# A change to a kernel

A Trainium2 kernel in raw Bass. Each change is traced through the code before it is run; then its result is given, and at the end why.

## The inputs

The reference program's inputs, by name, type and shape:

~~~text
x: float32 [64, 32, 128]
cond_1024: float32 [64, 128]
L0_cond_Wx: float32 [128, 128]
L0_cond_Wh: float32 [128, 128]
L0_cond_b: float32 [128]
L0_ffn_ws1: float32 [128, 128]
L0_ffn_bs1: float32 [128]
L0_ffn_ws2: float32 [128, 128]
L0_ffn_bs2: float32 [128]
L0_ffn_We1: float32 [31, 128, 128]
L0_ffn_Be1: float32 [31, 128]
L0_ffn_We2: float32 [31, 128, 128]
L0_ffn_Be2: float32 [31, 128]
L0_ffn_Wr: float32 [128, 31]
L0_ffn_br: float32 [31]
L1_cond_gate_w: float32 [384, 4]
L1_cond_gate_b: float32 [4]
L1_cond_time_w: float32 [128, 8]
L1_cond_time_b: float32 [8]
L1_cond_ew1: float32 [4, 128, 512]
L1_cond_eb1: float32 [4, 512]
L1_cond_ew2: float32 [4, 512, 128]
L1_cond_eb2: float32 [4, 128]
L1_cond_sw1: float32 [128, 512]
L1_cond_sb1: float32 [512]
L1_cond_sw2: float32 [512, 128]
L1_cond_sb2: float32 [128]
L1_ffn_gate_w: float32 [8, 128]
L1_ffn_w1: float32 [8, 128, 512]
L1_ffn_b1: float32 [8, 512]
L1_ffn_w2: float32 [8, 512, 128]
L1_ffn_b2: float32 [8, 128]
~~~

## The kernel

This version passes the check below. Parts that the changes do not touch are left out, as marked.

~~~python
from contextlib import ExitStack
import concourse.bass as bass
from concourse import mybir
ACT = mybir.ActivationFunctionType
ALU = mybir.AluOpType
AX = mybir.AxisListType.X
F32 = mybir.dt.float32
F32R = mybir.dt.float32r
BF16 = mybir.dt.bfloat16
I32 = mybir.dt.int32
U32 = mybir.dt.uint32
B, T, D = 64, 32, 128
NT = B * T
P = 128
TILES = NT // P
C0 = 512
J0 = NT // C0
C1 = 1024
E0, K0 = 31, 3
N0 = E0 + 1
# ... lines 21 to 30 left out
R_BC = R_B0 + N0
# ... lines 32 to 36 left out
SQ = 3
T0 = 4 * SQ
# ... lines 39 to 47 left out
DENSE = [(0, q) for q in range(J0)] + [(e, SQ) for e in range(1, N0)]
N_ITEMS0 = len(DENSE)
NA = 15
N_A = J0 + NA
LAG0 = 3
NG0 = 5
ORDER = [0, SQ] + list(range(1, SQ))
N_BLK = N0 // 4
Q1 = NT // C0
SEEN = {0: (0, NT), 1: (0, NT), 2: None, 3: (T_HEAD * B, NT), 4: (0, NT)}
def y_bank(u):
    return (0, SQ)[u] if u < 2 else (u + 1) % 2
def columns(e, q):
    a, b = q * C0, (q + 1) * C0
# ... lines 62 to 70 left out
UNITS = [(0, q, 0, C0) for q in ORDER]
for _q in range(Q1):
    UNITS += [(_e, _q) + columns(_e, _q) for _e in range(1, NC_) if columns(_e, _q)]
UNITS[-2:] = [u[:2] + half for half in ((0, C0 // 2), (C0 // 2, C0)) for u in UNITS[-2:]]
# ... lines 75 to 89 left out
ROW = D + 1 + EF
TS = 256
STATIC = EF
DYN = NT * KF // TS - 1
NTAU = STATIC + DYN
RANKS = NT
N_PIECE = RANKS // P
AWAY = 1 << 20
XR = 16
KB = 1024
WR = 4
def build(nc, x, cond, Wx, Wh, rb, ws1, bs1, ws2, bs2, We1, Be1, We2, Be2, Wr, br,
          cgw, cgb, ctw, ctb, ew1, eb1, ew2, eb2, sw1, sb1, sw2, sb2, fgw, fw1, fb1, fw2, fb2, out):
    ctx = ExitStack()
    with ctx:
        TOP = 207 * KB
        base = (nc.sbuf_base + 63) // 64 * 64
        ctx.enter_context(nc.sbuf_tensor("arena", [P, TOP // 4], F32))
        def at(name, offset, shape, dt):
            return nc.alloc_sbuf_tensor_at(name, shape, dt, offset=base + offset)
        free = [190 * KB + 896]
        def sb(name, shape, dt):
            size = 1
            for n in shape[1:]:
                size *= n
            size *= 2 if dt == BF16 else 4
            t = at(name, free[0], shape, dt)
            free[0] += (size + 31) // 32 * 32
            assert free[0] <= TOP, (name, free[0])
            return t
        def sem(name):
            return ctx.enter_context(nc.semaphore(name))
        x_f = at("x_f", 0, [P, NT], F32)
        xrow_a = at("xrow_a", 96 * KB, [P, XR, 2, ROW], F32)
        xrow_b = at("xrow_b", 8 * KB, [P, NTAU - XR, 2, ROW], F32)
        h_f = at("h_f", 8 * KB, [P, NT], F32)
        c_f = at("c_f", 8 * KB, [P, NT], F32)
        w1d = at("w1d", 74 * KB, [P, 2, 2, H], F32R)
        in_hi = at("in_hi", 16 * KB, [P, NT], F32R)
        in_lo = at("in_lo", 24 * KB, [P, NT], F32R)
# ... lines 130 to 136 stand in the diff
        rawf_a = at("rawf_a", 64 * KB, [P, 2, H], F32)
        rawf_b = at("rawf_b", 84 * KB, [P, 2, H], F32)
        yg = at("yg", 109 * KB, [P, 2, C0], F32)
        g0a = at("g0a", 64 * KB, [P, 2, NG0, C0], F32)
        g0c = at("g0c", 8 * KB, [P, 2, 2, C0], F32)
        wc1 = at("wc1", 64 * KB, [P, NC_, 2, H], F32R)
        wc2 = at("wc2", 84 * KB, [P, NC_, 2, H], F32R)
        rawc1 = at("rawc1", 64 * KB, [P, NC_, 2, H], F32)
        rawc2 = at("rawc2", 84 * KB, [P, NC_, 2, H], F32)
        b2diag = at("b2diag", 0, [P, TILES, D], F32)
        xtok = at("xtok", 114 * KB, [P, 2, 4, D], F32)
        hid0 = at("hid0", 109 * KB, [P, 3, C0], F32)
        yg0 = at("yg0", 129 * KB, [P, 3, C0], F32)
        hid = at("hid", 118 * KB, [P, 4, C0], F32)
        hid_hi = at("hid_hi", 126 * KB, [P, RING, C0], F32R)
        hid_lo = at("hid_lo", 138 * KB, [P, RING, C0], F32R)
        wf1 = at("wf1", 150 * KB, [P, EF, 2, H], F32R)
        gates_T = at("gates_T", 167 * KB, [GW, NT], F32)
        stage0 = at("stage0", 84 * KB, [P, T0, D], F32)
        xr_a = at("xr_a", 16 * KB, [P, XR0 // 2, 2, D], F32)
        xr_b = at("xr_b", 24 * KB, [P, XR0 // 2, 2, D], F32)
        yr = at("yr", 167 * KB, [P, 4, 2, D], F32)
        hr = at("hr", 171 * KB, [P, 3, TR], F32)
        xs0 = at("xs0", 175 * KB, [P, 3, TR], F32)
        w1d0 = at("w1d0", 187 * KB, [P, 2, D], F32)
        zero0 = at("zero0", 189 * KB, [P, 2, D], F32)
        ygat = at("ygat", 168 * KB, [P, T0, K0, D], F32)
        ysb = at("ysb", 82 * KB, [P, 3, 2, D], F32)
        bsb = at("bsb", 85 * KB, [P, 2, 2, D], F32)
        o2 = at("o2", 88 * KB, [P, TILES, D], F32)
        obias = at("obias", 88 * KB, [P, TILES, D], F32)
        o1 = at("o1", 16 * KB, [P, TILES, D], F32)
        empty9 = at("empty9", 104 * KB, [P, S1, ROW], F32)
        nat = at("nat", 182 * KB, [P, TILES, D], F32)
        stage = at("stage", 182 * KB, [P, TILES, ROW], F32)
        R0 = 90 * KB
        gates = at("gates", R0, [P, TILES, GW], F32)
        g_r1 = at("g_r1", R0 + 2 * KB, [P, TILES, GW], F32)
        ex = at("ex", R0 + 4 * KB, [P, TILES, GW], F32)
        taken = at("taken", R0 + 6 * KB, [P, TILES, GW], BF16)
        lg0 = at("lg0", R0 + 7 * KB, [P, TILES, E0 + 9], F32)
        left = at("left", R0 + 9 * KB + 512, [P, TILES, E0 + 9], F32)
        top8 = at("top8", R0 + 12 * KB, [P, TILES, 8], F32)
        take8 = at("take8", R0 + 12 * KB + 512, [P, TILES, 8], F32)
# ... lines 181 to 191 left out
        wx = sb("wx", [D, D], F32)
        wh = sb("wh", [D, D], F32)
        rb_c = sb("rb_c", [P, 1], F32)
        wr = sb("wr", [D, E0], F32)
        br_b = sb("br_b", [P, E0], F32)
        be2 = sb("be2", [GW, D], F32)
        cond_n = sb("cond_n", [B, D], F32)
# ... lines 199 to 276 left out
        ps = ctx.enter_context(nc.psum_tensor("ps", [P, 8, 512], F32))
        bank = lambda n: ps[:, n, :]
        gt_d = nc.dram_tensor("gt_d", (GW, C0), F32, kind="Internal").ap()
        xd = nc.dram_tensor("xd", (ROWS0, D), F32, kind="Internal").ap()
        yd = nc.dram_tensor("yd", (NT0 * TR, D), F32, kind="Internal").ap()
        disp = nc.dram_tensor("disp", (RANKS * S1, ROW), F32, kind="Internal").ap()
        out2 = nc.dram_tensor("out2_d", (NT, D), F32, kind="Internal").ap()
# ... lines 284 to 288 left out
        s_rnnw = sem("s_rnnw")
        s_rt = sem("s_rt")
        s_small = sem("s_small")
        s_w0 = sem("s_w0")
        s_w0b = sem("s_w0b")
        s_wc = sem("s_wc")
        s_wc2 = sem("s_wc2")
        s_b2 = sem("s_b2")
        s_gd = sem("s_gd")
        s_g0a = [sem(f"s_g0a{p}") for p in range(2)]
        s_yst = [sem(f"s_yst{k}") for k in range(4)]
        s_fill = sem("s_fill")
        s_base = [sem(f"s_base{p}") for p in range(2)]
        s_disp = sem("s_disp")
        s_ld = [sem(f"s_ld{k}") for k in range(NTAU)]
        s_w1d = [sem(f"s_w1d{k}") for k in range(2)]
        s_sa = [sem(f"s_sa{k}") for k in range(2)]
        s_gath = s_sa + [s_disp]
        s_o2 = sem("s_o2")
        s_sum = sem("s_sum")
        s_fin = sem("s_fin")
        s_base2 = sem("s_base2")
        s_zero = sem("s_zero")
        s_id = sem("s_id")
        s_const = sem("s_const")
        s_pk = sem("s_pk")
        s_away = sem("s_away")
        s_condp = sem("s_condp")
        s_cond = sem("s_cond")
        s_xp = sem("s_xp")
        s_xt = sem("s_xt")
        s_rowp = sem("s_rowp")
        s_cols = sem("s_cols")
        s_silue = sem("s_silue")
        s_silu = sem("s_silu")
        s_modp = sem("s_modp")
# ... lines 325 to 332 stand in the diff
        s_shift = sem("s_shift")
        s_ex = sem("s_ex")
        s_gates = sem("s_gates")
# ... lines 336 to 343 stand in the diff
        s_w1d0 = sem("s_w1dz")
        s_thi = sem("s_thi")
        s_ty = sem("s_ty")
        s_yo = sem("s_yo")
        s_g3 = sem("s_g3")
        s_sum0 = sem("s_sum0")
        s_back = sem("s_back")
        s_z0 = sem("s_z0")
        s_hid0 = sem("s_hid0")
        s_hg0 = sem("s_hg0")
        s_y0 = sem("s_y0")
        s_x1 = sem("s_x1")
        s_x1hi = sem("s_x1hi")
        s_x1lo = sem("s_x1lo")
        s_wcl = sem("s_wcl")
        s_full = sem("s_full")
        s_hid = sem("s_hid")
        s_hia = sem("s_hia")
        s_hiv = sem("s_hiv")
        s_lo = sem("s_lo")
        s_y = sem("s_y")
        s_ev = sem("s_ev")
        s_c = sem("s_c")
        s_xtp = sem("s_xtp")
        s_xte = sem("s_xte")
        s_agg = sem("s_agg")
        s_lac = sem("s_lac")
        s_la = sem("s_la")
        s_shc = sem("s_shc")
        s_exc = sem("s_exc")
        s_gc = sem("s_gc")
        s_gcp = sem("s_gcp")
        s_gcT = sem("s_gcT")
        s_wfl = sem("s_wfl")
        s_b2z = sem("s_b2z")
        s_gexp = sem("s_gexp")
# ... lines 380 to 412 left out
        def z_bank(n):
            return 4 + (n if n < N_A else n - N_A) % 4
# ... lines 415 to 420 left out
        def dense_gate(n):
            k = n - J0
            if n < N_A:
                return g0a[:, k // NG0 % 2, k % NG0, :]
            return g0c[:, (k - NA) // 2 % 2, (k - NA) % 2, :]
# ... lines 426 to 451 left out
        def _(sp):
# ... lines 453 to 463 left out
            small = [(rows[R_B0:R_B0 + 1, :], bs1.unsqueeze(0)), (rows[R_B0 + 1:R_BC, :], Be1),
# ... lines 465 to 469 left out
                     (be2[0:E0, :], Be2), (be2[E0:N0, :], bs2.unsqueeze(0)),
# ... lines 471 to 475 left out
            half = N0 // 2
            for raw, routed, shared, landed in ((raw1, We1, ws1, s_w0), (raw2, We2, ws2, s_w0b)):
                sp.dma_start(raw[:, 0, :], shared).then_inc(landed, 16)
                sp.dma_start(raw[:, 1:half, :], routed[0:half - 1].rearrange("e k f -> k e f")).then_inc(landed, 16)
                sp.dma_start(raw[:, half:N0, :], routed[half - 1:E0].rearrange("e k f -> k e f")).then_inc(landed, 16)
# ... lines 481 to 490 left out
            def gates_c(k):
                a, b = NA + 2 * k, min(NA + 2 * k + 2, E0)
                sp.dma_start(g0c[:, k % 2, 0:b - a, :].rearrange("p e t -> p (e t)"),
# ... lines 494 to 497 left out
            sp.dma_start(gt_d, gates_T[:, SQ * C0:NT]).then_inc(s_gd, 16)
# ... lines 499 to 512 left out
            sp.wait_ge(s_z0, J0)
# ... lines 514 to 522 left out
            for t in range(NT0):
# ... lines 524 to 531 left out
                if t == 24:
                    sp.wait_ge(s_g3, SQ)
# ... lines 534 to 604 left out
        def _(pool):
# ... lines 606 to 612 left out
            G.memset(gates[:, :, E0:N0], 1.0).then_inc(s_const, 1)
# ... lines 614 to 633 left out
            G.memset(empty9[:, :, D:D + 1].bitcast(I32), AWAY).then_inc(s_away, 1)
# ... lines 635 to 645 left out
            def residual(q):
                cut = slice(q * C0, (q + 1) * C0)
                G.tensor_tensor(x_f[:, cut], x_f[:, cut], h_f[:, cut], ALU.add).then_inc(s_res, 1)
            pool.wait_ge(s_h, 9)
            residual(0)
            for q in range(SQ):
                scatter0(q)
            for q in range(1, 4):
                if q < SQ:
# ... lines 655 to 659 left out
            pool.wait_ge(s_w0, 48)
            for j in range(DYN0):
# ... lines 662 to 665 left out
                G.tensor_copy(w1d0[:, j % 2, :], raw1[:, bass.ds(expert_of0[j], 1), :].rearrange("p e f -> p (e f)")
# ... lines 667 to 670 left out
            pool.wait_ge(s_idx, SQ + 1)
# ... lines 672 to 677 left out
            pool.wait_ge(s_back, SQ)
            for s in range(2):
                link(G.iota(stage[64 * s:64 * s + 64, :, D].bitcast(I32), pattern=[[2, TILES]], base=s,
# ... lines 681 to 693 left out
            def send(most, ready):
                n = sent
                while n < len(to_send) and n < sent + most and to_send[n][0] < ready:
# ... lines 697 to 699 left out
                    if n == 0 or to_send[n - 1][0] != g:
                        pool.wait_ge(s_idx, SQ + 1 + g + 1)
                        pool.wait_ge(s_ctk, g + 1)
                        pool.wait_ge(s_row, g + 1)
                    scatter(g, i, k)
                    n += 1
                return n
            for u in range(NU):
                if u == Q1 + 1:
                    biases()
                sent = send(2 if u < NU - 4 else 3, sum(1 for g in range(NG) if ENDS[g] + 4 <= u))
            sent = send(len(to_send), NG)
            for t in range(NTAU):
                pool.wait_ge(s_yev, 2 * t + 2)
                if t == 0:
                    for k in range(2):
                        pool.wait_ge(s_base[k], 64)
                if t == 1:
                    pool.wait_ge(s_base2, 16 * 8)
                if t >= 2:
                    added(pool, t - 2)
                for a in range(2):
                    G.indirect_dma_start(
                        out=(out_rows, out2)[t % 2],
                        out_offset=bass.IndirectOffsetOnAxis(ap=xrow(t)[:, a, D:D + 1].bitcast(U32), axis=0),
                        in_=ysb[:, t % 3, a, :], in_offset=None, bounds_check=NT - 1, oob_is_err=False,
                        compute_op=ALU.add).then_inc(s_sa[t % 2], 16)
            added(pool, NTAU - 1)
            added(pool, NTAU - 2)
        @block.scalar
        def _(act):
            A = nc.scalar
            act.dma_start(wx[:], Wx).then_inc(s_rnnw, 16)
            act.dma_start(rb_c[:], rb.unsqueeze(1)).then_inc(s_rnnw, 16)
            act.wait_ge(s_cond, 2)
            nc.scalar.activation(silu_e[:], cond2[:], ACT.Exp, scale=-1.0).then_inc(s_silue, 1)
# ... lines 736 to 750 stand in the diff
                A.activation(h_f[:, t * B:(t + 1) * B], ps[:, t % 2, 0:B], ACT.Tanh,
                             bias=rb_c[:, 0:1]).then_inc(s_h, 1)
# ... lines 753 to 761 stand in the diff
                e, q = DENSE[n]
                act.wait_ge(s_z0, n + 1)
                if n >= 3:
                    if n - 3 < J0:
                        act.wait_ge(s_y0, n - 2)
                    else:
                        act.wait_ge(s_hg0, n - 2 - J0)
                A.activation(hid0[:, n % 3, :], bank(z_bank(n)), ACT.Gelu,
                             bias=cols[:, R_B0 + e:R_B0 + e + 1]).then_inc(s_hid0, 1)
            for n in range(N_A):
                item0(n)
            def wc_high(k):
                w, raw, e = (wc1, rawc1, k) if k < NC_ else (wc2, rawc2, k - NC_)
                if k < NC_:
                    act.wait_ge(s_wc, 32)
                else:
                    act.wait_ge(s_wc2, 16 * NC_)
                A.activation(w[:, e, 0, :], raw[:, e, 1, :], ACT.Copy).then_inc(s_wch, 1)
            for t in range(NT0):
                act.wait_ge(s_m1, t + 1)
                if t < E0:
                    bias = cols[:, R_B0 + 1 + t:R_B0 + 2 + t]
                else:
                    act.wait_ge(s_w1d0, 2 * (t - E0) + 2)
                    bias = b1d0[:, (t - E0) % 2:(t - E0) % 2 + 1]
                if t >= 3:
                    act.wait_ge(s_ty, t - 2)
                A.activation(hr[:, t % 3, :], bank(6 + t % 2)[:, 0:TR], ACT.Gelu, bias=bias).then_inc(s_thi, 1)
                if t in WC_AT:
                    wc_high(WC_AT.index(t))
            for n in range(N_A, N_ITEMS0):
                item0(n)
            def x1_hi(k):
                q = ORDER[k]
                cut = slice(q * C0, (q + 1) * C0)
                act.wait_ge(s_x1, SQ + k + 1)
                A.activation(in_hi[:, cut], x_f[:, cut], ACT.Copy).then_inc(s_x1hi, 1)
            x1_hi(0)
            x1_hi(1)
            def tokens_out(g):
                i, n, _ = GROUPS[g]
                act.wait_ge(s_ctp, g + 1)
                A.activation(stage[:, i:i + n, 0:D], bank(3)[:, 0:n * D].rearrange("p (i d) -> p i d", d=D),
                             ACT.Copy).then_inc(s_ctk, 1)
            for u in range(NU):
                e, q, lo, hi = UNITS[u]
                for f in range(FC):
                    n = FC * u + f
                    src = bank(4 + n % 4)[:, lo:hi]
# ... lines 811 to 816 left out
                    A.activation(hid[:, n % 4, lo:hi], src, ACT.Gelu_apprx_tanh, bias=bias).then_inc(s_hid, 1)
                    if not cast_by_vector(u, f):
                        if n >= RING:
                            act.wait_ge(s_y, n - RING + 1)
                        A.activation(hid_hi[:, n % RING, lo:hi], src, ACT.Gelu_apprx_tanh,
# ... lines 822 to 828 left out
                    if n in (22, 25, 28, 31):
# ... lines 830 to 833 left out
                        A.activation(xtok[:, k % 2, :, :], bank(3).rearrange("p (i d) -> p i d", d=D),
                                     ACT.Copy).then_inc(s_xte, 1)
                    if n == 16:
                        act.wait_ge(s_lac, 1)
                        A.activation(la[:], ps[:, 2, 0:EC], ACT.Copy).then_inc(s_la, 1)
                    if n == 18:
                        act.wait_ge(s_shc, 1)
                        A.activation(ex_c[:], sh_c[:], ACT.Exp).then_inc(s_exc, 1)
                    if n == 22:
                        act.wait_ge(s_gcp, 1)
                        A.activation(gc_T[:].rearrange("p e b -> p (e b)"), ps[:, 2, 64:64 + EC * B],
                                     ACT.Copy).then_inc(s_gcT, 1)
# ... lines 846 to 850 left out
            A.activation(gat[:], stage[:, :, D + 1:ROW], ACT.Exp).then_inc(s_gexp, 1)
            for k in range(4):
                act.wait_ge(s_obp, k + 1)
                A.activation(obias[:, 4 * k:4 * k + 4, :].rearrange("p i d -> p (i d)"), bank(4 + k),
                             ACT.Copy).then_inc(s_ob, 1)
            def split_x(t):
# ... lines 857 to 859 left out
                A.activation(xs_hl[:, t % 3, 0, :], bank(t % 2)[:, 0:TS], ACT.Copy).then_inc(s_xhi, 1)
            def exps(t):
                if t >= 4:
                    act.wait_ge(s_g, t - 3)
                A.activation(exf[:, t % 4, :, :], xrow(t)[:, :, D + 1:ROW], ACT.Exp).then_inc(s_exf, 1)
# ... lines 865 to 867 left out
            for t in range(NTAU + 2):
                if t >= 2:
                    k = t - 2
                    act.wait_ge(s_g, k + 1)
                    for a in range(2):
# ... lines 873 to 875 left out
                        A.activation(bsb[:, k % 2, a, :], bank(6 + a)[:, P:2 * P], ACT.Copy,
                                     scale=g_f[:, k % 4, a:a + 1]).then_inc(s_bs, 1)
                if t < NTAU:
                    if t >= 2:
                        act.wait_ge(s_hl, t - 1)
                    for h in range(2):
# ... lines 882 to 884 left out
                        for to_hi in range(1 + h):
                            if to_hi and t >= 3:
                                act.wait_ge(s_m2, 2 * (t - 3) + 2)
                            for f in (2 * h, 2 * h + 1):
# ... lines 889 to 892 left out
                                op = A.activation(split_at(t, f, True) if to_hi else hid_at(t, f),
                                                  bank(2 + 2 * (t % 2) + h)[:, TS * (f % 2):TS * (f % 2) + TS],
# ... lines 895 to 901 left out
        def _(dve):
# ... lines 903 to 927 left out
            def topk(lg, tiles, n, k, take, part, pad):
                if part == 0:
# ... lines 930 to 933 left out
                    cut = slice(tiles[0], tiles[-1] + 1)
                    V.tensor_tensor(g_r1[:, cut, 0:n], lg[:, cut, 0:n],
                                    top8[:, cut, 0:1].broadcast_to([P, len(tiles), n]),
                                    ALU.subtract).then_inc(s_shift, 1)
                    link(V.tensor_copy(take[:, cut, 0:k], top8[:, cut, 0:k]))
                else:
# ... lines 940 to 943 left out
                    cut = slice(tiles[0], tiles[-1] + 1)
# ... lines 945 to 947 left out
            def softmax(tiles, n, exs, out_g):
                cut = slice(tiles[0], tiles[-1] + 1)
# ... lines 950 to 956 left out
            def gates_T_out(q):
                dve.wait_ge(s_gTp, 4 * q + 4)
                V.tensor_copy(gates_T[:, q * C0:(q + 1) * C0], ps[0:GW, 3, :]).then_inc(s_gT, 1)
# ... lines 960 to 971 left out
            def stage_out(q):
                dve.wait_ge(s_htp, q + 1)
                V.tensor_copy(stage0[:, 4 * q:4 * q + 4, :].rearrange("p i d -> p (i d)"),
                              bank(4 + q % 2)).then_inc(s_st0, 1)
            def places0(q):
                cut = slice(4 * q, 4 * q + 4)
# ... lines 978 to 992 left out
            def tables0(part):
                if part == 0:
                    link(V.tensor_tensor(u_cnt[:], run0[:], base0[:], ALU.subtract))
# ... lines 996 to 998 left out
                elif part == 1:
                    link(V.tensor_tensor(u_cmp[:], cf[:, 0:E0].unsqueeze(2).broadcast_to([P, E0, E0]),
                                         cf[:, 0:E0].unsqueeze(1).broadcast_to([P, E0, E0]), ALU.is_ge))
                elif part == 2:
                    link(V.tensor_tensor(u_cmp[:], u_cmp[:], u_m[:].unsqueeze(1).broadcast_to([P, E0, E0]),
                                         ALU.mult))
                elif part == 3:
                    link(V.tensor_reduce(u_end[:], u_cmp[:], AX, ALU.add))
                elif part == 4:
# ... lines 1008 to 1010 left out
                elif part == 5:
# ... lines 1012 to 1014 left out
                else:
                    link(V.tensor_tensor(u_off[:], cf[0:1, 1:DYN0 + 1], u_off[:], ALU.subtract))
                    link(V.tensor_scalar(u_off[:], u_off[:], float(M0), float(TR), ALU.min, ALU.mult))
                    link(V.tensor_scalar(u_real[:], u_e[:], float(E0), None, ALU.is_lt))
                    link(V.tensor_tensor(u_off[:], u_off[:], u_real[:], ALU.mult))
                    V.scalar_tensor_tensor(tab0[:, 0, :], u_e[:], float(STR0), u_off[:], ALU.mult,
                                           ALU.add).then_inc(s_tab, 1)
                    V.tensor_scalar(tab0[:, 1, :], u_e[:], float(E0 - 1), 1.0, ALU.min, ALU.add).then_inc(s_tab, 1)
                    dve.wait_ge(s_tab, 3)
            def rows_of_results(part):
                shape = [P, T0, E0]
                if part == 0:
                    link(V.tensor_tensor(y_later[:], u_end[:], u_m[:], ALU.subtract))
                    link(V.tensor_tensor(y_later[:], y_later[:], cf[:, 0:E0], ALU.subtract))
                    link(V.tensor_scalar(y_later[:], y_later[:], float(TR), float(TR * (E0 - 1)), ALU.mult, ALU.add))
                    link(V.tensor_scalar(y_first[:], cf[:, 0:E0], float(TR), 1.0, ALU.mult, ALU.add))
                elif part == 1:
                    link(V.tensor_tensor(sloty[:], slot0[:], base0[:].unsqueeze(1).broadcast_to(shape), ALU.subtract))
                    link(V.scalar_tensor_tensor(later[:], sloty[:], float(TR),
                                                y_later[:].unsqueeze(1).broadcast_to(shape), ALU.is_ge, ALU.mult))
                elif part == 2:
                    link(V.tensor_tensor(sloty[:], sloty[:], later[:], ALU.add))
                    link(V.tensor_tensor(sloty[:], sloty[:], y_first[:].unsqueeze(1).broadcast_to(shape), ALU.add))
                else:
                    link(V.tensor_tensor(sloty[:], sloty[:], taken[:, 0:T0, 0:E0], ALU.mult))
            def results0():
                for i in range(T0):
                    V.max(tops[:, i, :], sloty[:, i, :]).then_inc(s_v, 1)
                    chain[0] += 1
                dve.wait_ge(s_v, chain[0])
                V.tensor_scalar(idxy[:], tops[:, :, 0:K0], -1.0, None, ALU.add).then_inc(s_idx, 1)
            def gates3(q):
                cut = slice(4 * q, 4 * q + 4)
                link(V.tensor_tensor(which[:], sloty[:, cut, :].unsqueeze(2).broadcast_to([P, 4, K0, E0]),
                                     tops[:, cut, 0:K0].unsqueeze(3).broadcast_to([P, 4, K0, E0]), ALU.is_equal))
                link(V.tensor_tensor(which[:], which[:], gates[:, cut, 0:E0].unsqueeze(2).broadcast_to([P, 4, K0, E0]),
# ... lines 1051 to 1061 stand in the diff
                route0(q, 0)
                if q < SQ:
                    stage_out(q)
                    places0(q)
                if q == SQ - 1:
                    pads()
                route0(q, 1)
                if q:
                    gates_T_out(q - 1)
# ... lines 1071 to 1082 stand in the diff
                k = n - J0
                if n < N_A:
                    dve.wait_ge(s_g0a[k // NG0 % 2], 16 * (k // NG0 // 2 + 1))
                else:
                    dve.wait_ge(s_g0a[(k - NA) // 2 % 2], 16 * ((k - NA) // 4 + 3 - (k - NA) // 2 % 2))
                if n >= 3 + J0:
                    dve.wait_ge(s_y0, n - 2)
                V.tensor_tensor(yg0[:, n % 3, :], hid0[:, n % 3, :], dense_gate(n), ALU.mult).then_inc(s_hg0, 1)
            def shared_out(q):
                cut = slice(q * C0, (q + 1) * C0)
                dve.wait_ge(s_y0, q + 1)
                if q == 0:
                    dve.wait_ge(s_res, 1)
                V.tensor_tensor(x_f[:, cut], x_f[:, cut], bank(q), ALU.add).then_inc(s_x1, 1)
            def combine(q, part):
                tiles = range(4 * q + 2 * part, 4 * q + 2 * part + 2)
                dve.wait_ge(s_gath[q], 16 * (4 * K0 + (T0 * K0 if q == 2 else 0)))
                for k in range(K0):
                    for i in tiles:
                        if k == 0:
                            op = V.tensor_scalar(ygat[:, i, 0, :], ygat[:, i, 0, :], g3[:, i, 0:1], None, ALU.mult)
                        else:
                            op = V.scalar_tensor_tensor(ygat[:, i, 0, :], ygat[:, i, k, :], g3[:, i, k:k + 1],
                                                        ygat[:, i, 0, :], ALU.mult, ALU.add)
                        if k < K0 - 1:
                            op.then_inc(s_v, 1)
                            chain[0] += 1
                        else:
                            op.then_inc(s_sum0, 1)
                    if k < K0 - 1:
                        dve.wait_ge(s_v, chain[0])
# ... lines 1114 to 1121 stand in the diff
                    rows_of_results(n - 7)
                elif n == 11:
                    results0()
                elif n < 12 + SQ:
                    shared_out(n - 12)
            def x_out(t):
                dve.wait_ge(s_tr, t + 1)
                if t >= 3:
                    dve.wait_ge(s_m1, t - 2)
                V.tensor_copy(xs0[:, t % 3, :], bank(4 + t % 2)[:, 0:TR]).then_inc(s_xlo, 1)
            def wc_low(k):
                w, raw, e = (wc1, rawc1, k) if k < NC_ else (wc2, rawc2, k - NC_)
                dve.wait_ge(s_wch, k + 1)
                V.tensor_tensor(w[:, e, 1, :], raw[:, e, 1, :], w[:, e, 0, :].bitcast(F32),
                                ALU.subtract).then_inc(s_wcl, 1)
            def y_out(t):
                dve.wait_ge(s_ty, t + 1)
                if t >= 4:
                    dve.wait_ge(s_yst[t % 4], 16 * (t // 4))
                V.tensor_copy(yr[:, t % 4, :, :].rearrange("p a d -> p (a d)"), bank(t % 2)[:, 0:TR]
                              ).then_inc(s_yo, 1)
            dve.wait_ge(s_gd, 16)
            x_out(0)
            x_out(1)
            for t in range(NT0 + 2):
                if t >= 2:
                    y_out(t - 2)
                if t + 2 < NT0:
                    x_out(t + 2)
                if t in (4, 6, 8):
                    gates3(t // 2 - 2)
                if t - 1 in WC_AT:
                    wc_low(WC_AT.index(t - 1))
            for n in range(N_A, N_ITEMS0):
                hg0(n)
                if n >= N_ITEMS0 - 2:
                    combine(0, n - N_ITEMS0 + 2)
            def x1(k):
                q = ORDER[k]
                cut = slice(q * C0, (q + 1) * C0)
                dve.wait_ge(s_res, 4)
                if q < SQ:
# ... lines 1164 to 1166 left out
                V.tensor_tensor(x_f[:, cut], x_f[:, cut], bank(q), ALU.add).then_inc(s_x1, 1)
            def x1_lo(k):
                q = ORDER[k]
                cut = slice(q * C0, (q + 1) * C0)
                dve.wait_ge(s_x1hi, k + 1)
                V.tensor_tensor(in_lo[:, cut], x_f[:, cut], in_hi[:, cut].bitcast(F32), ALU.subtract).then_inc(s_x1lo, 1)
# ... lines 1173 to 1176 left out
            def means(part):
                seg = x_f[:].rearrange("p (t b) -> p b t", b=B)
                cuts = (slice(0, T_HEAD), slice(T_HEAD, T_HEAD + T_WRIST), slice(T_HEAD + T_WRIST, T))
                if part < 3:
                    if part == 0:
                        dve.wait_ge(s_x1, SQ + 4)
# ... lines 1183 to 1193 left out
            def gate_c(part):
                if part == 0:
# ... lines 1196 to 1201 left out
                    V.tensor_tensor(sh_c[:], lgc[:, 0:EC], top8c[:, 0:1].broadcast_to([P, EC]),
                                    ALU.subtract).then_inc(s_shc, 1)
# ... lines 1204 to 1223 left out
            def lo(n, a, b):
                V.tensor_tensor(hid_lo[:, n % RING, a:b], hid[:, n % 4, a:b],
                                hid_hi[:, n % RING, a:b].bitcast(F32), ALU.subtract).then_inc(s_lo, 1)
            def evac(u):
# ... lines 1228 to 1230 left out
                if e == 0:
                    V.tensor_scalar(c_f[:, q * C0:(q + 1) * C0], bank(y_bank(u)), bias, None, ALU.add).then_inc(s_ev, 1)
# ... lines 1233 to 1235 left out
                V.scalar_tensor_tensor(yg[:, u % 2, a:b].rearrange("p (t b) -> p t b", b=B),
                                       bank(y_bank(u))[:, a:b].rearrange("p (t b) -> p t b", b=B), bias,
                                       gc_T[:, e - 1, :].unsqueeze(1).broadcast_to([P, (b - a) // B, B]),
                                       ALU.add, ALU.mult).then_inc(s_ev, 1)
            def own_add(u):
                _, q, a, b = UNITS[u]
                dve.wait_ge(s_ev, u + 1)
                add = V.tensor_tensor(c_f[:, q * C0 + a:q * C0 + b], c_f[:, q * C0 + a:q * C0 + b],
# ... lines 1244 to 1248 left out
            def wf_split(k):
# ... lines 1250 to 1259 left out
                V.tensor_tensor(low, raw, hi.bitcast(F32), ALU.subtract).then_inc(s_wfl, 1)
            def route1_top(g):
# ... lines 1262 to 1276 left out
                V.tensor_tensor(stage[:, i0:i0 + nt, D + 1:ROW], lgf[:, 0:nt, 0:EF],
                                top8f[:, 0:nt, 0:1].broadcast_to([P, nt, EF]), ALU.subtract).then_inc(s_row, 1)
            def route1_places(g):
                i0, nt, _ = GROUPS[g]
                dve.wait_ge(s_tk, J0 + g + 1)
                dve.wait_ge(s_rk, SQ + g + 1)
# ... lines 1283 to 1290 left out
                link(V.tensor_tensor(pick[:, 0:nt, 1], pick[:, 0:nt, 1], pick[:, 0:nt, 0], ALU.subtract))
# ... lines 1292 to 1295 left out
                dve.wait_ge(s_run, SQ + g + 1)
            def tables():
# ... lines 1298 to 1308 left out
                link(V.tensor_tensor(t_off[:], cf[0:1, 1:DYN + 1], t_off[:], ALU.subtract))
# ... lines 1310 to 1373 left out
            def split_x(t):
                dve.wait_ge(s_xhi, t + 1)
                V.tensor_tensor(xs_hl[:, t % 3, 1, :], bank(t % 2)[:, 0:TS], xs_hl[:, t % 3, 0, :].bitcast(F32),
                                ALU.subtract).then_inc(s_xlo, 1)
            def gate_f(t):
# ... lines 1379 to 1382 left out
                else:
                    e = slice(t, t + 1)
# ... lines 1385 to 1392 left out
            for t in range(NTAU + 2):
                if t >= 2:
                    k = t - 2
                    for a in range(2):
# ... lines 1397 to 1399 left out
                        V.scalar_tensor_tensor(ysb[:, k % 3, a, :], bank(6 + a)[:, 0:P], g_f[:, k % 4, a:a + 1],
                                               bsb[:, k % 2, a, :], ALU.mult, ALU.add).then_inc(s_yev, 1)
                if t < NTAU:
                    for h in range(2):
# ... lines 1404 to 1412 left out
                        op = V.tensor_tensor(split_pair(t, h, False), hid_pair(t, h),
                                             split_pair(t, h, True).bitcast(F32), ALU.subtract)
# ... lines 1415 to 1425 left out
        def _(pe):
            M = nc.tensor
            def mm3(o, wts, src, start=True, stop=True):
                (wa, wb), (va, vb) = wts, src
                M.matmul(o, wa, va, start=start, stop=False, skip_group_check=True)
                M.matmul(o, wa, vb, start=False, stop=False, skip_group_check=True)
                return M.matmul(o, wb, va, start=False, stop=stop, skip_group_check=True)
            def x_tile(i):
# ... lines 1434 to 1437 left out
                M.transpose(ps[:, 4 + i % 2, 0:P], nat[:, i, :], ident[:]).then_inc(s_xp, 1)
            pe.wait_ge(s_id, 1)
            for _ in range(9):
                M.matmul(ps[:, 7, 0:P], ident[:], ident[:], start=True, stop=True)
            pe.wait_ge(s_rnnw, 64)
            M.transpose(ps[:, 6, 0:B], cond_n[:], ident[0:B, 0:B]).then_inc(s_condp, 1)
            x_tile(0)
            x_tile(1)
            def x_part(t):
                if t % 2 == 0:
                    pe.wait_ge(s_xt, t // 2 + 1)
                M.matmul(ps[:, t % 2, 0:B], wx[:], x_f[:, t * B:(t + 1) * B], start=True, stop=False)
            def logits(q, k):
# ... lines 1451 to 1456 left out
                M.matmul(ps[:, 2, i * GW:i * GW + E0], h_f[:, i * P:(i + 1) * P], wr[:],
                         start=True, stop=True).then_inc(s_lgp, 1)
            def gates_turn(q, k):
# ... lines 1460 to 1463 left out
                M.transpose(ps[0:GW, 3, k * P:(k + 1) * P], gates[:, 4 * q + k, :], ident[:]).then_inc(s_gTp, 1)
            def rows_turn(q, half):
                if half == 0:
                    pe.wait_ge(s_h, 8 * q + 8)
# ... lines 1468 to 1470 left out
                for i in range(2 * half, 2 * half + 2):
                    op = M.transpose(bank(4 + q % 2)[:, i * P:(i + 1) * P],
                                     h_f[:, (4 * q + i) * P:(4 * q + i + 1) * P], ident[:])
                if half:
                    op.then_inc(s_htp, 1)
            def ranks0(q):
# ... lines 1477 to 1481 left out
                M.matmul(to[:, 0:4, :], below[:], taken[:, 4 * q:4 * q + 4, 0:E0], start=True, stop=False,
                         skip_group_check=True)
                for i in range(4):
                    op = M.matmul(to[:, i + 1:5, :], ones_b[:],
# ... lines 1486 to 1489 left out
            for q in range(SQ):
# ... lines 1491 to 1494 left out
                between[28 + 2 * k - k // 2].append((logits, 3, k))
            for i in range(2, TILES):
                between[i // 2].append((x_tile, i))
            for k in range(4):
                for q in range(3):
                    between[8 * q + 8 + k // 2].append((logits, q, k))
                    between[min(T, 8 * q + 19 + k)].append((gates_turn, q, k))
            x_part(0)
            for t in range(T):
                if t == 0:
                    pe.wait_ge(s_cond, 1)
                    prev = cond2[:, 0, :]
                else:
                    pe.wait_ge(s_h, t)
                    prev = h_f[:, (t - 1) * B:t * B]
                M.matmul(ps[:, t % 2, 0:B], wh[:], prev, start=False, stop=True).then_inc(s_step, 1)
                if t + 1 < T:
                    M.matmul(ps[:, (t + 1) % 2, P:2 * P], wx[:], ident[:], start=True, stop=True,
                             skip_group_check=True)
                    x_part(t + 1)
                for work in between[t]:
                    work[0](*work[1:])
                if t == 18:
                    pe.wait_ge(s_small, 16 * N_SMALL)
                    M.transpose(ps[:, 6, 128:128 + ROWS], rows[:], ident[0:ROWS, 0:ROWS]).then_inc(s_rowp, 1)
                if t == 19:
                    pe.wait_ge(s_silu, 1)
                    M.matmul(ps[:, 6, 256:256 + 2 * EC], silu2[:].rearrange("p a b -> p (a b)"), ctw_s[:],
                             start=True, stop=True).then_inc(s_modp, 1)
            pe.wait_ge(s_h, T)
            logits(3, 3)
            for work in between[T]:
                work[0](*work[1:])
            def item0(n):
                e, q = DENSE[n]
                cut = slice(q * C0, (q + 1) * C0)
# ... lines 1531 to 1545 stand in the diff
                    pe.wait_ge(s_w0b, 48)
                    pe.wait_ge(s_hid0, n + 1)
                    src = hid0[:, n % 3, :]
                else:
                    pe.wait_ge(s_hg0, n - J0 + 1)
                    src = yg0[:, n % 3, :]
                M.matmul(bank(q), raw2[:, e, :], src, start=False, stop=q < SQ, skip_group_check=True
                         ).then_inc(s_y0, 1)
            def open0(j):
                pe.wait_ge(s_gT, 4 if j == 3 else j + 1)
                if j == 2:
                    pe.wait_ge(s_lg, 4)
                M.matmul(bank(j), be2[:], gates_T[:, j * C0:(j + 1) * C0], start=True, stop=False,
                         skip_group_check=True)
            for n in range(N_A):
                item0(n)
                if n == 2:
                    for k in range(4):
                        gates_turn(3, k)
                for j in {1: (0, 1), 3: (2,), 5: (3,)}.get(n, ()):
                    open0(j)
                if n >= LAG0:
                    second0(n - LAG0)
            def turn0(t):
                pe.wait_ge(s_ld[t % XR0], 16 * (t // XR0 + 1))
                if t >= 2:
                    pe.wait_ge(s_xlo, t - 1)
                for a in range(2):
                    op = M.transpose(bank(4 + t % 2)[:, a * P:(a + 1) * P], xr0(t)[:, a, :],
                                     ident[:])
                op.then_inc(s_tr, 1)
            def first0(t):
                pe.wait_ge(s_xlo, t + 1)
                if t >= 2:
                    pe.wait_ge(s_thi, t - 1)
                if t < E0:
                    wts = raw1[:, t + 1, :]
# ... lines 1583 to 1586 left out
                M.matmul(bank(6 + t % 2)[:, 0:TR], wts, xs0[:, t % 3, :], start=True, stop=True).then_inc(s_m1, 1)
            def out0(t):
                e = slice(t + 1, t + 2) if t < E0 else bass.ds(expert_of0[t - E0], 1)
# ... lines 1590 to 1594 left out
                for a in range(2):
                    op = M.matmul(bank(t % 2)[:, a * P:(a + 1) * P], hr[:, t % 3, a * P:(a + 1) * P],
# ... lines 1597 to 1599 left out
            pe.wait_ge(s_hid0, N_A)
            for t in range(2):
                turn0(t)
            for n in range(N_A - LAG0, N_A):
# ... lines 1604 to 1613 left out
            def back(q):
# ... lines 1615 to 1617 left out
                for i in range(4):
                    op = M.transpose(bank(q)[:, i * P:(i + 1) * P], ygat[:, 4 * q + i, 0, :], ident[:])
                op.then_inc(s_back, 1)
            for n in range(N_A, N_ITEMS0):
                item0(n)
                if n >= N_A + LAG0:
# ... lines 1624 to 1627 left out
            def second(n):
                u, f = n // FC, n % FC
                e, q, a, b = UNITS[u]
                if f == 0:
                    if u >= 2:
                        pe.wait_ge(s_ev, u - 1)
                    if u == 1:
                        pe.wait_ge(s_x1, SQ + 2)
                    pe.wait_ge(s_wcl, 2 * NC_)
                pe.wait_ge(s_lo, n + 1)
                mm3(bank(y_bank(u))[:, a:b], (wc2[:, e, 0, f * P:(f + 1) * P], wc2[:, e, 1, f * P:(f + 1) * P]),
                    (hid_hi[:, n % RING, a:b], hid_lo[:, n % RING, a:b]), start=f == 0, stop=f == FC - 1
                    ).then_inc(s_y, 1)
            def residual_out(q):
                if q:
                    pe.wait_ge(s_xte, q)
                pe.wait_ge(s_x1, SQ + 4)
                for i in range(4):
                    op = M.transpose(bank(3)[:, i * P:(i + 1) * P],
                                     x_f[:, (4 * q + i) * P:(4 * q + i + 1) * P], ident[:])
                op.then_inc(s_xtp, 1)
            def tokens(g):
                i0, nt, _ = GROUPS[g]
                pe.wait_ge(s_c, g + 1)
                if g:
                    pe.wait_ge(s_tk, J0 + g)
                for i in range(nt):
                    op = M.matmul(ps[:, 2, 320 + i * EF:320 + (i + 1) * EF], c_f[:, (i0 + i) * P:(i0 + i + 1) * P],
# ... lines 1656 to 1661 left out
                for i in range(nt):
                    op = M.transpose(bank(3)[:, i * P:(i + 1) * P], c_f[:, (i0 + i) * P:(i0 + i + 1) * P], ident[:])
                op.then_inc(s_ctp, 1)
            def ranks(g):
                i0, nt, _ = GROUPS[g]
                pe.wait_ge(s_tk, J0 + g + 1)
                pe.wait_ge(s_pk, 9)
                if g:
                    pe.wait_ge(s_run, SQ + g)
                to = ps[:, 2, 352:392].rearrange("p (i e) -> p i e", e=EF)
                M.matmul(to[:, 0:nt, :], below[:], taken_f[:, i0:i0 + nt, :], start=True, stop=False, skip_group_check=True)
                for i in range(nt):
                    op = M.matmul(to[:, i + 1:nt + 1, :], ones_b[:],
# ... lines 1675 to 1677 left out
            for u in range(NU):
                e, q, a, b = UNITS[u]
                for f in range(FC):
# ... lines 1681 to 1685 left out
                    elif cast_by_vector((n - 4) // FC, f):
# ... lines 1687 to 1691 left out
                    cut = slice(q * C0 + a, q * C0 + b)
                    mm3(bank(4 + n % 4)[:, a:b], (wc1[:, e, 0, f * P:(f + 1) * P], wc1[:, e, 1, f * P:(f + 1) * P]),
                        (in_hi[:, cut], in_lo[:, cut])).then_inc(s_full, 1)
# ... lines 1695 to 1702 left out
                    if n == 16:
                        pe.wait_ge(s_agg, 3)
                        for k in range(3):
                            op = M.matmul(ps[:, 2, 0:EC], agg[:, k, :, :].rearrange("p a b -> p (a b)"),
                                          cgw_s[:, k, :], start=k == 0, stop=k == 2)
                        op.then_inc(s_lac, 1)
                    if n == 21:
                        pe.wait_ge(s_gc, 1)
                        pe.wait_ge(s_la, 1)
                        for k in range(EC):
                            op = M.matmul(ps[:, 2, 64 + k * B:64 + (k + 1) * B], gc_w[:, k, :], ident[0:B, 0:B],
# ... lines 1714 to 1727 left out
            M.transpose(ps[:, 2, 128:256], gat[:].rearrange("p i e -> p (i e)"), ident[:]).then_inc(s_gatp, 1)
            pe.wait_ge(s_b2, 16 * TILES)
            pe.wait_ge(s_gatT, 1)
            for k in range(4):
                M.matmul(bank(4 + k), gatT[:], b2diag[:, 4 * k:4 * k + 4, :].rearrange("p i d -> p (i d)"),
                         start=True, stop=True).then_inc(s_obp, 1)
            def turn(t):
# ... lines 1735 to 1737 left out
                for a in range(2):
                    op = M.transpose(bank(t % 2)[:, a * P:(a + 1) * P], xrow(t)[:, a, 0:D], ident[:])
                op.then_inc(s_tr, 1)
            def first(t):
# ... lines 1742 to 1746 left out
                for h in range(2):
                    if t >= 2:
                        pe.wait_ge((s_ra, s_rb)[h], t - 1)
                    for f in (2 * h, 2 * h + 1):
                        wts = wf1[:, t, :, :] if t < STATIC else w1d[:, (t - STATIC) % 2, :, :]
                        op = mm3(bank(2 + 2 * (t % 2) + h)[:, TS * (f % 2):TS * (f % 2) + TS],
# ... lines 1753 to 1755 left out
            def out_of(t):
# ... lines 1757 to 1759 left out
                else:
                    e = slice(t, t + 1)
                pe.wait_ge(s_wfl, 2 * min(t, STATIC - 1) + 2)
                pe.wait_ge(s_hl, t + 1)
                for a in range(2):
                    if t >= 1:
                        pe.wait_ge(s_yev, 2 * (t - 1) + a + 1)
                    o = bank(6 + a)
                    for f in range(FC):
                        s = slice(a * P, (a + 1) * P)
                        w = wf2[:, e, f, :, :].rearrange("p o a b -> p (o a b)")
                        M.matmul(o[:, 0:2 * P], split_at(t, f, True)[:, s], w, start=f == 0, stop=False,
                                 skip_group_check=True)
                        op = M.matmul(o[:, 0:P], split_at(t, f, False)[:, s], w[:, 0:P], start=False,
# ... lines 1774 to 1794 left out
def kernel(**inputs):
# ... lines 1796 to 1805 left out
    args.append(nc.dram_tensor("out_0_dram", (B, T, D), F32, kind="ExternalOutput").ap())
# ... lines 1807 to 1809 left out
~~~

## The check

Each version is built for the chip and then run in the instruction-level simulator with its race detector on. The run must end, and the outputs must be finite and agree with the reference within bounds. A version can fail by a data race, a semaphore race, a deadlock, NaN or inf, wrong values, a read of memory that it has not written, or a refusal by the build. The simulator fills memory that was never written with NaN and refuses most reads of bytes that still belong to an earlier tile.

## Change 1, to the kernel above

~~~diff
--- before.py
+++ after.py
@@ -130,7 +130,6 @@
         hid2h = at("hid2h", 16 * KB, [P, FC, TS], F32R)
         hid2l = at("hid2l", 20 * KB, [P, FC, TS], F32R)
         xs_hl = at("xs_hl", 24 * KB, [P, 3, 2, TS], F32R)
-        w1 = at("w1", 32 * KB, [P, 2, N0, D], F32R)
         raw1 = at("raw1", 135 * KB, [P, N0, D], F32)
         raw2 = at("raw2", 151 * KB, [P, N0, D], F32)
         wf2 = at("wf2", 32 * KB, [P, EF, FC, 2, P], F32R)
@@ -325,8 +324,6 @@
         s_mod = sem("s_mod")
         s_step = sem("s_step")
         s_h = sem("s_h")
-        s_inhi = sem("s_inhi")
-        s_inlo = sem("s_inlo")
         s_res = sem("s_res")
         s_lgp = sem("s_lgp")
         s_lg = sem("s_lg")
@@ -336,8 +333,6 @@
         s_gTp = sem("s_gTp")
         s_gT = sem("s_gT")
         s_v = sem("s_v")
-        s_whi = sem("s_whi")
-        s_wlo = sem("s_wlo")
         s_wch = sem("s_wch")
         s_htp = sem("s_htp")
         s_st0 = sem("s_st0")
@@ -736,15 +731,6 @@
             def route_exp(q, cut, n, shifts):
                 act.wait_ge(s_shift, shifts)
                 nc.scalar.activation(ex[:, cut, 0:n], g_r1[:, cut, 0:n], ACT.Exp).then_inc(s_ex, 1)
-            def in_high(q):
-                cut = slice(q * C0, (q + 1) * C0)
-                act.wait_ge(s_h, 8 * q + 8)
-                A.activation(in_hi[:, cut], h_f[:, cut], ACT.Copy).then_inc(s_inhi, 1)
-            def w_high(b):
-                act.wait_ge(s_w0, 48)
-                cut = slice(4 * b, 4 * b + 4)
-                A.activation(w1[:, 0, cut, :], raw1[:, cut, :], ACT.Copy).then_inc(s_whi, 1)
-            slots = (18, 19, 20, 22, 24, 26, 27, 28)
             act.wait_ge(s_rnnw, 64)
             for t in range(T):
                 act.wait_ge(s_step, t + 1)
@@ -753,9 +739,6 @@
                 if t % 8 == 5 and t > 8:
                     q = t // 8 - 1
                     route_exp(q, slice(4 * q, 4 * q + 4), E0, q + 1)
-                if t in slots:
-                    w_high(slots.index(t))
-            in_high(3)
             route_exp(3, slice(12, 16), E0, 4)
             act.wait_ge(s_cols, 1)
             def item0(n):
@@ -1051,11 +1034,6 @@
                                      ALU.mult))
                 V.tensor_reduce(g3[:, cut, :], which[:], AX, ALU.add).then_inc(s_g3, 1)
                 dve.wait_ge(s_g3, q + 1)
-            def w_low(b):
-                dve.wait_ge(s_whi, b + 1)
-                cut = slice(4 * b, 4 * b + 4)
-                V.tensor_tensor(w1[:, 1, cut, :], raw1[:, cut, :], w1[:, 0, cut, :].bitcast(F32),
-                                ALU.subtract).then_inc(s_wlo, 1)
             dve.wait_ge(s_const, 7)
             for q in range(4):
                 dve.wait_ge(s_h, 8 * q + 8)
@@ -1071,12 +1049,6 @@
                 if q == 1:
                     biases_and_modulation()
                     dve.wait_ge(s_cols, 1)
-                if q == 2:
-                    w_low(0)
-                    w_low(1)
-            cut = slice(SQ * C0, NT)
-            dve.wait_ge(s_inhi, 1)
-            V.tensor_tensor(in_lo[:, cut], h_f[:, cut], in_hi[:, cut].bitcast(F32), ALU.subtract).then_inc(s_inlo, 1)
             gates_T_out(3)
             def hg0(n):
                 dve.wait_ge(s_hid0, n + 1)
@@ -1114,8 +1086,6 @@
             for n in range(N_A):
                 if n >= J0:
                     hg0(n)
-                if n < J0 or n in (5, 7):
-                    w_low(2 + n if n < J0 else 6 + (n - 5) // 2)
                 if n < 7:
                     tables0(n)
                 elif n < 11:
@@ -1531,15 +1501,11 @@
                 if n < J0:
                     pe.wait_ge(*((s_st0, SQ), (s_st0, SQ), (s_mod, 1), (s_run, SQ))[n])
                     pe.wait_ge(s_w0, 48)
-                    M.matmul(bank(z_bank(n)), raw1[:, 0, :], h_f[:, cut], start=True, stop=True).then_inc(s_z0, 1)
-                    return
-                if n < N_A or n >= N_A + 4:
+                elif n < N_A or n >= N_A + 4:
                     pe.wait_ge(s_hid0, n - 3)
                 else:
                     pe.wait_ge(*((s_xlo, NT0 - 1), (s_xlo, NT0), (s_thi, NT0 - 1), (s_thi, NT0))[n - N_A])
-                pe.wait_ge(s_inlo, 1)
-                pe.wait_ge(s_wlo, e // 4 + 1)
-                mm3(bank(z_bank(n)), (w1[:, 0, e, :], w1[:, 1, e, :]), (in_hi[:, cut], in_lo[:, cut])).then_inc(s_z0, 1)
+                M.matmul(bank(z_bank(n)), raw1[:, e, :], h_f[:, cut], start=True, stop=True).then_inc(s_z0, 1)
             def second0(n):
                 e, q = DENSE[n]
                 if n < J0:
~~~

### Trace

1. The diff, hunk by hunk.
 - Hunk 1 drops `w1` (32 KB, [P, 2, 32, 128] F32R, 32 KB long).
 - Hunk 2 drops semaphores `s_inhi` and `s_inlo`.
 - Hunk 3 drops `s_whi` and `s_wlo`.
 - Hunks 4 and 5 (ACT) drop `in_high`, `w_high`, `slots` and their calls.
 - Hunk 6 (DVE) drops `w_low`.
 - Hunk 7 (DVE) drops `w_low(0)`, `w_low(1)` and the write of `in_lo` for quarter 3.
 - Hunk 8 (DVE) drops the remaining `w_low` calls among the first `N_A` items.
 - Hunk 9 (PE): `item0` now uses one F32 matmul for every n, reading `raw1[:, e, :]` and `h_f[:, cut]`, with the `s_inlo` and `s_wlo` waits gone.

2. Constants. `NT` = 2048, `C0` = 512, `J0` = 4, `SQ` = 3, `N0` = 32, `N_A` = 4 + 15 = 19. `DENSE` has 4 + 31 = 35 items. Items 0..3 are (0, 0..3), and item n ≥ 4 is (n - 3, 3). So 31 items now read `h_f[:, 1536:2048]`, where `in_hi` and `in_lo` served before.

3. Removed semaphores. Increments of `s_whi`, `s_wlo`, `s_inhi` and `s_inlo` go together with `w_low`'s wait, the DVE `s_inhi` wait and the two PE waits. No printed wait on them remains, so no wait is orphaned.

4. Operand legality. `raw1[:, e, :]` is [128, 128] F32 and `h_f[:, cut]` is [128, 512] F32. The output is 512 fp32 in one bank, exactly 2 KiB, within the Trainium skill's one-bank limit in "PSUM — Partial Sum Buffer". The same form already ran for n < 4. `start=True` on each item clears that bank's bits before a single product, and no other group is open in banks 4 to 7 for these items by the printed lines. Closed.

5. Is `raw1` loaded before items 4 and later? Items 0..3 each execute `pe.wait_ge(s_w0, 48)` on the same queue, and three DMAs of 16 make 48. Values 0..31 of e are all covered. Closed.

6. Is `h_f` complete? PE has `pe.wait_ge(s_h, T)` before `logits(3, 3)`, ahead of all of `item0`. Closed for the initial write.

7. Does `raw1` stay intact until item 34? It spans 135 to 151 KB. `yg0` is 3 x 2 KB at 129 KB, ending at 135 KB, so it abuts. `hid_hi`, `hid_lo` (138 KB) and `wf1` (150 KB) do overlap. The first `hid_hi` write on ACT needs the unit's matmul, `s_full`, which PE issues after the last `item0`. The skill page "TensorE: Matmul & The Clock Gate" says matmuls start and complete in program order, so the dense reads precede it. `first0` also reads `raw1[:, t + 1, :]` in the passing code, between the two halves of the dense items, so the buffer outlives the first half. The load of `wf1`'s data is in omitted lines, so its order is not judged.

8. Does `h_f` stay intact until item 34? `h_f` is at 8 KB, 2048 x 4 = 8 KB, so bytes 8 to 16 KB. Quarter 3 is 14 to 16 KB. Other names at that address are `xrow_b`, `c_f` and `g0c`. `g0c` is `at("g0c", 8 * KB, [P, 2, 2, C0], F32)`: 2 x 2 x 2 KB = 8 KB, the same bytes. Its part [1, 1] starts at 8 + 6 = 14 KB, exactly quarter 3 of `h_f`.

9. Who writes `g0c`? `gates_c(k)` on SP: `a, b = NA + 2 * k, min(NA + 2 * k + 2, E0)`, into `g0c[:, k % 2, 0:b - a, :]`.
 - k = 0: gates 15, 16 to 8..12 KB.
 - k = 1: gates 17, 18 to 12..16 KB, so gate 18 covers 14..16 KB.
 - k = 3: gates 21, 22 to the same place.
 - k = 5: gates 25, 26.
 - k = 7: gates 29, 30.

10. Who reads it? `dense_gate(n)` for n ≥ 19 returns `g0c[:, (k - NA) // 2 % 2, (k - NA) % 2, :]` with k = n - 4. Item 22 (k = 18) reads [1, 1] at 14 KB. `hg0` first waits `s_g0a[1] >= 16 * (0 + 3 - 1)` = 32: one increment from the `g0a` block of parity 1, the second from `gates_c(1)`. The load has therefore landed before `hg0(22)`.

11. Question: do later items read `h_f` after that load? Item 34: `item0(34)` waits `s_hid0 >= 31`. ACT's item 30 waits `s_hg0 >= 30 - 2 - 4` = 24, that is `hg0(27)` done, which is after `hg0(22)` on DVE. So the gates of expert 18 or later occupy 14..16 KB whenever item 34 streams `h_f[:, 1536:2048]`. Items 29 to 33 follow likewise. The hidden state is certainly gone there. The old code read `in_hi` at 22..24 KB and `in_lo` at 30..32 KB, clear of `g0c`.

12. Question: is each such write ordered with the PE reads? `gates_c(3)` refills slot 1. Its data need only follow the DVE reads of gates 17 and 18, at `s_hg0` = 19; its own waits are in omitted lines. On the PE side, `item0(23)` waits `s_hid0 >= 20`, `item0(24)` waits 21, `item0(25)` waits 22. None waits on `s_g0a`. PE runs several items ahead of `hg0`: item 25 may run with `hid0(21)` finished. So nothing printed makes PE's reads of 14..16 KB wait until the DMA has landed.

13. Can the opposite order, all nearby PE reads before the DMA, be forced by omitted SP waits? `hg0(25)` needs gate 21 from `gates_c(3)`, and ACT's `hid0(28)` needs `hg0(25)`. If SP waited for the last `h_f` read, `s_z0` = 35, item 34 could not run, since it needs `s_hid0` = 31 and so `hg0(27)`; that would be a deadlock. The passing code has no such wait. Every late load thus lies between PE reads, with `item0`'s own waits from item 23 on naming only `s_hid0`, which trails the load by several items. At least some reads, such as item 26 after `s_hid0 >= 23` against the load of gate 22, have no order from completion to read.

14. First pair. The printed `sp.wait_ge(s_z0, J0)` covers only items 0..3, the former readers of `h_f` by `item0`. Items 4..18 read the same 2 KB afterwards. `item0(19)` to `item0(22)` wait `s_xlo` or `s_thi` values, neither tied to `s_g0a`. `gates_c(1)` and these reads are another likely unordered pair; the exact place of its call is omitted.

15. Other `h_f` readers, `residual`, `logits`, `rows_turn` and the recurrence's own matmul (`prev`), are unchanged. `x1` uses `x_f` and `bank(3)`, so the wrong products of expert items would reach quarter 3 of the result.

16. Weighing. The deciding fault is that `g0c` lies on `h_f`: DMA writes of gates land at 14..16 KB while PE now reads those bytes as the moving operand, with no semaphore between. Wrong values would follow too, on every schedule, but they are seen only at the end, while the race detector meets the DMA and matmul accesses during the run. Removed waits give no deadlock, and the build has nothing to refuse. The forecast is a data race, with wrong values as the second possibility.

Verdict before the run: it fails with a data race (chance of passing: 3 in 100).

### Result

The version read memory that it had not written, or went out of bounds.

~~~text
RuntimeError: Attempt to read data for sbuf tensor h_f_52 (id: 10) accessed memory that's potentially conflicting with
  - g0c_67 (line 109, 
~~~

## Trying a fix

Steps 8 and 11 found this overlap, though the verdict named a race: the refused read is of `h_f_52`, the conflicting tensor `g0c_67`. The message is cut after `line 109`. `g0c` needs 8 KB apart from live `h_f`; removing `w1` frees 32 to 64 KB.

~~~diff
--- before.py
+++ after.py
@@ -138,5 +138,5 @@
         yg = at("yg", 109 * KB, [P, 2, C0], F32)
         g0a = at("g0a", 64 * KB, [P, 2, NG0, C0], F32)
-        g0c = at("g0c", 8 * KB, [P, 2, 2, C0], F32)
+        g0c = at("g0c", 32 * KB, [P, 2, 2, C0], F32)
         wc1 = at("wc1", 64 * KB, [P, NC_, 2, H], F32R)
         wc2 = at("wc2", 84 * KB, [P, NC_, 2, H], F32R)
~~~

`g0c` now spans 32 to 40 KB, so `h_f` stays whole at 8 to 16 KB until item 34. No other printed tensor there is live: `w1` held these bytes through the dense items, and `wf2` likely fills them only during the later units. The gate semaphores keep their counts. The main risks are a `wf2` write ordered only against PE, a left-out tensor in that range, and some order that the removed waits supplied; each seems small. Chance of passing: 82 in 100.

The patched version passed the check.

The pass confirms that moving `g0c` off `h_f` is enough for the simulator; the patched version was not run on a chip. The patch cures the fault and keeps the whole change, giving up only 8 of the 32 KB that removing `w1` freed. The forecast's later `wf2` fill and absence of a left-out tensor in that range were guesses at lines not printed. The pass shows no conflict there, but not which waits order those accesses.

## Why change 1 failed

The deciding rule, from the check's own sentence on the simulator, is that most reads of bytes another tensor has taken are refused. The likely reader is an expert item's `M.matmul(bank(z_bank(n)), raw1[:, e, :], h_f[:, cut], ...)`.

Before the change these items read `in_hi` and `in_lo`, and only items 0 to 3 read `h_f`; the printed SP line `sp.wait_ge(s_z0, J0)` likely covers those, though the calls of `gates_c` are in left-out lines. A chip would be harmed too: by the code, the matmuls would multiply gate values.

The trace in hindsight. Step 16 went wrong, after step 12 misled it. Step 12 held that "nothing printed makes PE's reads of 14..16 KB wait until the DMA has landed". For the load of gates 17 and 18 the waits do so transitively from item 28 on at the latest: `s_hid0`, then `s_hg0`, then `s_g0a`. Step 11 had traced that very chain for item 34, and showed an ordered read of bytes `g0c` had taken. The check's own sentence about bytes that belong to an earlier tile describes that as a refused read, not as a data race. Step 16 ranked a possible race above this certain event.

Item 28 waits for hid0(24), hence for hg0(21), which reads gate 17 and waits the same 32 on `s_g0a[1]`.

Step 13 says "The passing code has no such wait". SP's waits around `gates_c` are not printed, but for `gates_c(3)` this follows: a wait for `s_z0` = 35 ahead of it would have deadlocked the passing code too. Its next claim, "Every late load thus lies between PE reads", is too wide: the printed waits do not show it for `gates_c(7)`, since `hg0(33)` is the first to need its gates.

A race of later `g0c` loads with PE reads was not shown by the run. The patched version has neither it nor the wrong values, because the two tensors no longer overlap.

To carry over. When a change makes instructions read an older buffer for longer, list every tensor placed over its bytes and follow the semaphore chain between the load and the late reads. If the chain orders the load first, the fault is a read of another tensor's bytes, not a race. If nothing orders either first, the pair races. The overlap is harmless only where every such read is ordered before the load.
